# A change to a kernel

A Trainium2 kernel in raw Bass. Each change is traced through the code before it is run; then its result is given, and at the end why.

## The inputs

From the reference program:

~~~python
kernel_name = 'mk_macaron_d1_jaxref_r4_767e16'
_drawn_inputs = setup_inputs
def setup_inputs(seed: int=0):
    np.random.seed(seed)
    _w = jnp.asarray
    def _L0_attn_setup():
        import jax, jax.numpy as jnp
        import numpy as np
        EMBED = 256
        HEADS = 16
        key = jax.random.key(seed)
        ks = jax.random.split(key, 6)
        N, S = (1, 1024)
        half = EMBED // 2
        x = jax.random.normal(ks[0], (N, S, EMBED), dtype=jnp.float32)
        Wq = jax.random.normal(ks[1], (half, half), dtype=jnp.float32) * 0.02
        Wk = jax.random.normal(ks[2], (half, half), dtype=jnp.float32) * 0.02
        Wv = jax.random.normal(ks[3], (half, half), dtype=jnp.float32) * 0.02
        Wo = jax.random.normal(ks[4], (EMBED, half), dtype=jnp.float32) * 0.02
        bo = jnp.zeros((EMBED,), dtype=jnp.float32)
        return {'x': x, 'Wq': Wq, 'Wk': Wk, 'Wv': Wv, 'Wo': Wo, 'bo': bo}
    _L0_attn_in = _L0_attn_setup()
    def _L0_ffn_setup():
        import jax, jax.numpy as jnp
        import numpy as np
        B, N, D = (4, 512, 256)
        SPARSITY = 0.01
        key = jax.random.key(seed)
        k1, k2, k3 = jax.random.split(key, 3)
        x = jax.random.normal(k1, (B, N, D), dtype=jnp.float32)
        spatial = jax.random.normal(k2, (D, D), dtype=jnp.float32) * 0.02
        freq = jnp.fft.fft(spatial, axis=-1)
        k = int(D * SPARSITY)
        mag = jnp.abs(freq)
        kth = jax.lax.top_k(mag, k)[0][:, -1:]
        w_sparse = jnp.where(mag >= kth, freq, 0.0 + 0j)
        bias = jax.random.normal(k3, (D,), dtype=jnp.float32) * 0.01
        return {'x': x, 'w_freq_real': jnp.real(w_sparse).astype(jnp.float32), 'w_freq_imag': jnp.imag(w_sparse).astype(jnp.float32), 'bias': bias}
    _L0_ffn_in = _L0_ffn_setup()
    _d = {'L0_attn_x': _L0_attn_in['x'], 'L0_attn_Wq': _L0_attn_in['Wq'], 'L0_attn_Wk': _L0_attn_in['Wk'], 'L0_attn_Wv': _L0_attn_in['Wv'], 'L0_attn_Wo': _L0_attn_in['Wo'], 'L0_attn_bo': _L0_attn_in['bo'], 'L0_ffn_w_freq_real': _L0_ffn_in['w_freq_real'], 'L0_ffn_w_freq_imag': _L0_ffn_in['w_freq_imag'], 'L0_ffn_bias': _L0_ffn_in['bias']}
    _x0 = _d['L0_attn_x']
    _d['L0_attn_x'] = jax.random.normal(jax.random.fold_in(jax.random.key(seed), 1), (8, 512, 256), dtype=_x0.dtype)
    del _x0
    return _d
def setup_inputs(seed=0):
    import zlib
    import numpy as np
    out = dict(_drawn_inputs(seed))
    spreads = {'L0_attn_bo': (0.0, 0.1)}
    factors = {'L0_attn_Wq': 8.0,
     'L0_attn_Wk': 8.0,
     'L0_attn_Wv': 8.0,
     'L0_attn_Wo': 8.0,
     'L0_ffn_bias': 6.884}
    for name, (base, spread) in spreads.items():
        noise = np.random.default_rng([zlib.crc32(name.encode()), seed]).standard_normal(out[name].shape)
        drawn = base * np.exp(spread * noise) if base else spread * noise
        out[name] = jnp.asarray(drawn.astype(out[name].dtype))
    for name, factor in factors.items():
        out[name] = (out[name] * factor).astype(out[name].dtype)
    return out
~~~

## The kernel

This version passes the check below. Parts that the changes do not touch are left out, as marked.

~~~python
import concourse.bass as bass
from concourse import mybir
from contextlib import ExitStack
F32 = mybir.dt.float32
BF16 = mybir.dt.bfloat16
I32 = mybir.dt.int32
ALU = mybir.AluOpType
ACT = mybir.ActivationFunctionType
AX = mybir.AxisListType
B, S, E = 8, 512, 256
H, Dh = 16, 8
HD = H * Dh
P = 128
T = S // P
C = E // P
PARTS = 3
TERMS = PARTS * PARTS
SROW = TERMS * Dh
ROWS = SROW + PARTS
EPS = 1e-5
SCORE_SCALE = 1.0 / float(E // H) ** 0.5
SAFE_SCORE = 60.0
SAFE_PRODUCT = (SAFE_SCORE / SCORE_SCALE) ** 2 / 1.05
NORM_POWER = -0.5
QUADS = 16
PAIRS = 2 * QUADS
PRING = 4
HALF = E // 2 + 1
COL = 32
DEN = 2 * Dh
PREFIX = {0: ["T1_0", "T1_1"], 1: ["F1_0", "F1_1"], 2: ["F1_2", "F1_3"], 4: ["LT"], 5: ["KT"], 6: ["QT"],
          7: ["V"], 8: ["N"], 9: ["NT"]}
SUFFIX = {3: ["WO_0"], 4: ["WO_1"], 5: ["WO_2"], 6: ["WO_3"], 10: ["T3_0"], 11: ["T3_1"],
          12: ["F2_0"], 13: ["F2_1"], 14: ["F2_2"], 15: ["F2_3"]}
GUARD_SLOT = 10
NORM0_SLOT = 11
NPRE = sum(len(v) for v in PREFIX.values())
NSUF = sum(len(v) for v in SUFFIX.values())
FIRST = [(0, "T1_0", 0), (0, "T1_1", 0), (1, "F1_0", 0), (1, "F1_1", 0), (1, "F1_2", 0), (1, "F1_3", 0),
# ... lines 40 to 42 left out
SUFFIX_LAST = {1: ["WO_0"], 2: ["WO_1"], 3: ["WO_2"], 4: ["WO_3"], 6: ["T3_0"], 7: ["T3_1"],
               8: ["F2_0"], 9: ["F2_1"], 10: ["F2_2"], 12: ["F2_3"]}
LAST = [(0, name, B - 1) for name in ("WO_0", "WO_1", "WO_2", "WO_3")] + \
       [(1, name, B - 1) for name in ("T3_0", "T3_1", "F2_0", "F2_1", "F2_2", "F2_3")]
PROLOGUE, EPILOGUE = -1, B
def static(v):
    return isinstance(v, int)
def ring_base(it):
    if static(it) and it <= 0:
        return 0 if it == PROLOGUE else len(FIRST)
    if static(it) and it == EPILOGUE:
        return ring_base(B - 1) + NSUF
    return it * (NPRE + NSUF) + (NPRE - NSUF)
def jobs_of(it):
    if static(it) and it in (PROLOGUE, EPILOGUE):
        return FIRST if it == PROLOGUE else LAST
    pre, suf = PREFIX, SUFFIX
    if static(it) and it == 0:
        pre, suf = PREFIX_0, {}
    if static(it) and it == B - 1:
        pre, suf = {}, SUFFIX_LAST
    return [job for s in range(QUADS)
            for job in [(s, name, it - 1) for name in suf.get(s, [])] + [(s, name, it + 1) for name in pre.get(s, [])]]
def evac_count(name, b, it):
    if static(b) and (name, b) in [job[1:] for job in FIRST]:
        it = PROLOGUE
    jobs = [job[1:] if static(it) else job[1] for job in jobs_of(it)]
    return ring_base(it) + jobs.index((name, b) if static(it) else name) + 1
def quad_units(s):
    g, par, kt = s // 8, (s % 8) // 4, s % 4
    return g, par, kt, [8 * g + 2 * j + par for j in range(4)]
def build_macaron(nc, x, wq_t, wk_t, wv_t, wo_rows, bo, w_re, w_im, bias, cos_tab, sin_tab, ident_in,
                  head_ones_in, out):
    x_v = x.rearrange("b (p t) e -> b p (t e)", t=T)
    out_v = out.rearrange("b (p t) e -> b p (t e)", t=T)
    q_scr = nc.dram_tensor("q_scr", [HD, PARTS, S], BF16, kind="Internal").ap()
    k_scr = nc.dram_tensor("k_scr", [HD, PARTS, PARTS, S], BF16, kind="Internal").ap()
    ctx = ExitStack()
    with ctx:
        def sb(name, shape, dt=F32):
            return ctx.enter_context(nc.sbuf_tensor(name, shape, dt))
        def sem(name):
            return ctx.enter_context(nc.semaphore(name))
        ident = sb("ident", [P, P])
        head_ones = sb("head_ones", [P, 32], BF16)
        cos_sb = sb("cos_sb", [P, C, HALF])
        sin_sb = sb("sin_sb", [P, C, HALF])
        wre_sb = sb("wre_sb", [P, C, E])
# ... lines 91 to 114 left out
        rstd = [sb(f"rstd{i}", [P, T]) for i in range(3)]
        xT = sb("xT", [P, T, C, P])
        leftT = sb("leftT", [P, S])
        qp = sb("qp", [P, PARTS, S], BF16)
        kp = sb("kp", [P, PARTS, S], BF16)
        rest = sb("rest", [P, S])
        sq_q = sb("sq_q", [P, S], BF16)
        sq_k = sb("sq_k", [P, S], BF16)
        QS = [sb(f"QS{i}", [P, H, S], BF16) for i in range(2)]
        KS = [sb(f"KS{i}", [P, H, S], BF16) for i in range(2)]
        VS = [sb(f"VS{i}", [P, T, H, COL]) for i in range(2)]
        probs = [sb(f"probs{i}", [P, 2, S]) for i in range(PRING)]
        ot_t = sb("ot_t", [P, S // 32, 32])
        recip = sb("recip", [P, S // 32, 2])
        on = sb("on", [P, S // 32, 32])
# ... lines 130 to 133 left out
        worst = sb("worst", [1, 1])
        safe = sb("safe", [1, 1], I32)
        neg_max = sb("neg_max", [P, T, H])
        shift = sb("shift", [H, PARTS, S], BF16)
        shift_rest = sb("shift_rest", [H, S])
        ones_row = sb("ones_row", [H, S], BF16)
        scores = [ctx.enter_context(nc.psum_tensor(f"scores{i}", [P, 2, S], F32)) for i in range(2)]
        ot = [ctx.enter_context(nc.psum_tensor(f"ot{i}", [P, S], F32)) for i in range(2)]
        misc = [ctx.enter_context(nc.psum_tensor(f"misc{i}", [P, S], F32)) for i in range(2)]
# ... lines 143 to 145 left out
        small_loaded = sem("small_loaded")
        x_loaded = [sem(f"x_loaded{i}") for i in range(2)]
        ones_set = sem("ones_set")
        ks_ones = sem("ks_ones")
# ... lines 150 to 155 left out
        evacuated = sem("evacuated")
# ... lines 157 to 163 left out
        qp_step = sem("qp_step")
        kp_step = sem("kp_step")
        sq_done = sem("sq_done")
        x2_begun = sem("x2_begun")
        q_stored = [sem(f"q_stored{g}") for g in range(2)]
        k_stored = [sem(f"k_stored{g}") for g in range(2)]
        rows_loaded = [sem(f"rows_loaded{g}") for g in range(2)]
        guard_step = sem("guard_step")
        shift_zeroed = sem("shift_zeroed")
        waking_set = sem("waking_set")
        max_ready = sem("max_ready")
        max_used = sem("max_used")
        maxT_ready = sem("maxT_ready")
        shift_step = sem("shift_step")
        shift_ready = sem("shift_ready")
        shift_loaded = sem("shift_loaded")
        scores_ready = sem("scores_ready")
        exp_done = sem("exp_done")
        quad_done = sem("quad_done")
# ... lines 183 to 187 left out
        def wait(eng, s, value):
            if static(value) and value <= 0:
                return
            eng.wait_ge(s, value)
        def wait_alone(eng, s, value):
            if not static(value):
                value = eng.to_reg(value)
                eng.wait_ge(ones_set, 1)
            wait(eng, s, value)
        def iterations(eng, body):
            body(0, 0)
            with eng.Fori(1, B - 1, 2) as i:
                body(i, 1)
                body(i + 1, 0)
            body(B - 1, 1)
        def half_bank(bank):
            return bank[:, 0:C * HALF].rearrange("p (c e) -> p c e", c=C)
        def bank_of(n, base):
            return misc[(n + (base if static(base) else 0)) % 2]
        def is_first(it):
            return static(it) and it == 0
        def is_last(it):
            return static(it) and it == B - 1
        @block.sync
        def _(sp):
            def load_x(b, par):
                sp.dma_start(x_in[par][:, :, :].rearrange("p t e -> p (t e)"), x_v[b]).then_inc(x_loaded[par], 16)
            def stack_parts(b, par, it):
                halves = [(g, slice(64 * g, 64 * (g + 1)), slice(8 * g, 8 * (g + 1))) for g in range(2)]
                for g, half, heads in halves:
                    wait_alone(sp, kp_step, 3 * (b + 1))
                    wait_alone(sp, rows_loaded[g], 64 * b)
                    sp.dma_start(k_scr[half].rearrange("r i j s -> r i (j s)"),
                                 kp[half, :, :].rearrange("r j s -> r (j s)").unsqueeze(1)
                                 .to_broadcast([64, PARTS, PARTS * S])).then_inc(k_stored[g], 16)
                    wait_alone(sp, qp_step, 3 * (b + 1))
                    sp.dma_start(q_scr[half], qp[half, :, :]).then_inc(q_stored[g], 16)
                    wait_alone(sp, quad_done, QUADS * (b - 1))
                    wait_alone(sp, k_stored[g], 16 * (b + 1))
                    sp.dma_start(KS[par][0:SROW, heads, :],
                                 k_scr[half].rearrange("(h d) i j s -> (d i j) h s", d=Dh)).then_inc(rows_loaded[g], 16)
                    wait_alone(sp, q_stored[g], 16 * (b + 1))
                    for j in range(PARTS):
                        sp.dma_start(QS[par][j:SROW:PARTS, heads, :],
                                     q_scr[half].rearrange("(h d) i s -> (d i) h s", d=Dh)).then_inc(rows_loaded[g], 16)
            def shift_rows(b, par):
                wait_alone(sp, shift_ready, b + 1)
                for j in range(PARTS):
                    sp.dma_start(QS[par][SROW + j:SROW + j + 1, :, :], shift[:, j, :]).then_inc(shift_loaded, 16)
            def store_out(b, it):
                for i in range(2):
                    wait_alone(sp, evacuated, evac_count(f"F2_{2 * i + 1}", b, it))
                    sp.dma_start(out_v[b][:, 2 * i * E:2 * (i + 1) * E],
                                 x_out[:, 2 * i:2 * i + 2, :].rearrange("p t e -> p (t e)")).then_inc(out_stored, 16)
            def store_last_out(b):
                for t in range(T):
                    sp.wait_ge(evacuated, evac_count(f"F2_{t}", b, EPILOGUE))
                    sp.dma_start(out_v[b][:, t * E:(t + 1) * E], x_out[:, t, :]).then_inc(out_stored, 16)
# ... lines 246 to 249 left out
            sp.dma_start(bias_raw[:, :], bias.partition_broadcast(P)).then_inc(small_loaded, 16)
            sp.dma_start(bo_sb[:, :], bo.partition_broadcast(P)).then_inc(small_loaded, 16)
            sp.dma_start(wo_sb[:, :], wo_rows).then_inc(small_loaded, 16)
            load_x(1, 1)
            sp.wait_ge(ones_set, 1)
            for i in range(2):
                for j in range(PARTS):
                    sp.dma_start(KS[i][SROW + j:SROW + j + 1, :, :], ones_row[:, :]).then_inc(ks_ones, 16)
            stack_parts(0, 0, PROLOGUE)
            def body(it, par):
                if not (static(it) and it + 2 >= B):
                    wait_alone(sp, evacuated, ring_base(it))
                    load_x(it + 2, par)
                if not is_last(it):
                    stack_parts(it + 1, 1 - par, it)
                    shift_rows(it + 1, 1 - par)
                if not is_first(it):
                    store_out(it - 1, it)
# ... lines 268 to 276 left out
        def _(pool):
# ... lines 278 to 285 left out
            def rstd_of(k, count, tiles=slice(0, T)):
                wait_alone(pool, mv_done[k], count)
                nc.gpsimd.tensor_scalar(veps[k][:, tiles], mv[k][:, tiles, 1], EPS, None, ALU.add).then_inc(veps_done[k], 1)
                wait(pool, veps_done[k], count)
                nc.gpsimd.tensor_tensor(rstd[k][:, tiles], veps[k][:, tiles], power[:, tiles], ALU.pow).then_inc(rstd_done[k], 1)
            def add_bias(buf, done, k, count, tiles=slice(0, T)):
                wait(pool, normed[k], count)
                nc.gpsimd.tensor_tensor(buf[:, tiles, :], buf[:, tiles, :],
                                        half_bias[:, :].unsqueeze(1).to_broadcast([P, tiles.stop - tiles.start, E]),
                                        ALU.add).then_inc(done, 1)
            def square(parts, sq, step, b):
                wait(pool, step, 3 * b + 1)
                nc.gpsimd.tensor_tensor(sq[:, :], parts[:, 0, :], parts[:, 0, :], ALU.mult).then_inc(sq_done, 1)
            rstd_of(0, 1)
            pool.wait_ge(small_loaded, 16 * 7)
            nc.gpsimd.tensor_scalar(half_bias[:, :], bias_raw[:, :], 0.5, None, ALU.mult).then_inc(bias_set, 1)
            pool.wait_ge(bias_set, 1)
            add_bias(x_in[0], xb_done, 0, 1)
            rstd_of(1, 1)
# ... lines 305 to 309 left out
            def body(it, par, tail=True):
                if not is_first(it) and not is_last(it):
                    rstd_of(1, it + 2)
                if not is_last(it):
                    square(kp, sq_k, kp_step, it + 1)
                if not is_first(it):
                    rstd_of(2, it)
                if not is_last(it):
                    square(qp, sq_q, qp_step, it + 1)
                if not is_first(it):
                    add_bias(x2, x2b_done, 2, it)
                if tail:
                    rstd_of(0, it + 3)
                    add_bias(x_in[par], xb_done, 0, it + 3)
# ... lines 324 to 334 left out
        def _(act):
            act.dma_start(cos_sb[:, :, :], cos_tab.rearrange("(c p) e -> p c e", p=P)).then_inc(re_loaded, 16)
            act.dma_start(sin_sb[:, :, :], sin_tab.rearrange("(c p) e -> p c e", p=P)).then_inc(im_loaded, 16)
            act.dma_start(ident[:, :], ident_in).then_inc(ident_loaded, 16)
            act.dma_start(head_ones[:, :], head_ones_in).then_inc(small_loaded, 16)
            act.dma_start(wq_sb[:, :], wq_t).then_inc(small_loaded, 16)
            act.dma_start(wk_sb[:, :], wk_t).then_inc(small_loaded, 16)
            act.dma_start(wv_sb[:, :], wv_t).then_inc(small_loaded, 16)
            for piece, bank, copy in ((1, scores[0][:, 0], even[0]), (3, scores[1][:, 0], even[1])):
                act.wait_ge(ffn_mm, piece)
                nc.scalar.copy(copy[:, :, :], half_bank(bank)).then_inc(ffn_copied, 1)
            for piece, bank, copy in ((5, scores[0][:, 0], even[2]), (6, scores[0][:, 1], odd)):
                act.wait_ge(ffn_mm, piece)
                nc.scalar.mul(copy[:, :, :], half_bank(bank), 0.5 / E).then_inc(ffn_copied, 1)
            act.wait_ge(shift_ready, 1)
            for j in range(PARTS):
                act.dma_start(QS[0][SROW + j:SROW + j + 1, :, :], shift[:, j, :]).then_inc(shift_loaded, 16)
            def body(b, par):
                for u in range(PAIRS):
                    wait(act, scores_ready, PAIRS * b + u + 1)
                    wait(act, quad_done, QUADS * b + (u - PRING) // 2 + 1)
                    nc.scalar.activation(probs[u % PRING][:, :, :], scores[u % 2][:, :, :], ACT.Exp,
                                         scale=SCORE_SCALE).then_inc(exp_done, 1)
            iterations(act, body)
        @block.tensor
        def _(pe):
            mm = nc.tensor.matmul
            def spectral(bank, lhsT, rhs):
                for m in range(C):
                    for c in range(C):
                        last = mm(bank[:, m * HALF:(m + 1) * HALF], lhsT[:, c, m * P:(m + 1) * P], rhs[:, c, :],
                                  start=c == 0, stop=c == C - 1)
                last.then_inc(ffn_mm, 1)
            def keep_awake(n, bank=ot[1][:, :]):
                for _ in range(n):
                    mm(bank, waking[:, 0:P], waking[:, :], start=True, stop=True)
# ... lines 371 to 378 left out
            def job(name, n, base, b, it):
                bank = bank_of(n, base)
                def after(done):
                    (wait_alone if name == "NT" else wait)(pe, evacuated, evac_count(done, b, it))
# ... lines 383 to 407 left out
                                  start=True, stop=True)
                elif name == "N":
                    wait_alone(pe, sq_done, 2 * (b + 1))
                    mm(bank[0:32, :], head_ones[:, :], sq_q[:, :], start=True, stop=True)
                    last = mm(bank[32:64, :], head_ones[:, :], sq_k[:, :], start=True, stop=True)
                elif name == "NT":
                    after("N")
                    last = mm(bank[0:1, 0:64], norms[:, :], ident[0:64, 0:64], start=True, stop=True)
                last.then_inc(misc_ready, 1)
            def score_pair(b, par, u):
                g, _, kt, heads = quad_units(u // 2)
                if u in (0, PAIRS // 2):
                    rows_ready(b, g)
                wait(pe, exp_done, PAIRS * b + u - 1)
                for i in range(2):
                    h = heads[2 * (u % 2) + i]
                    last = mm(scores[u % 2][:, i, :], KS[par][0:ROWS, h, kt * P:(kt + 1) * P],
                              QS[par][0:ROWS, h, :], start=True, stop=True)
                last.then_inc(scores_ready, 1)
            def rows_ready(b, g):
                wait(pe, rows_loaded[g], 64 * (b + 1))
                if g == 0:
                    wait(pe, shift_loaded, 48 * (b + 1))
            def value_quad(b, par, s):
                g, p, kt, heads = quad_units(s)
                if s == 0:
                    wait(pe, evacuated, evac_count("V", 0, PROLOGUE) if is_first(b) else ring_base(b))
                if s % 8 == 0:
                    wait(pe, ot_taken, 2 * b + g - 1)
                wait(pe, exp_done, PAIRS * b + 2 * s + 2)
                for j, h in enumerate(heads):
                    last = mm(ot[g][COL * j:COL * (j + 1), :], VS[par][:, kt, h, :],
                              probs[(2 * s + j // 2) % PRING][:, j % 2, :], start=s % 8 == 0, stop=s % 8 == 7)
                last.then_inc(quad_done, 1)
            def maxima(b, par, base):
                wait_alone(pe, guard_step, 3 * (b + 1))
                small = pe.value_load(safe[0:1, 0:1], min_val=0, max_val=1)
                with pe.If(small == 0):
                    wait(pe, evacuated, base)
                    wait(pe, rows_loaded[0], 64 * (b + 1))
                    wait(pe, rows_loaded[1], 64 * (b + 1))
                    for h in range(H):
                        for t in range(T):
                            n = h * T + t
                            if n >= 2:
                                wait(pe, max_used, H * T * b + n - 1)
                            mm(misc[n % 2][:, :], QS[par][0:SROW, h, t * P:(t + 1) * P], KS[par][0:SROW, h, :],
                               start=True, stop=True).then_inc(max_ready, 1)
                    wait(pe, max_used, H * T * (b + 1))
                    for t in range(T):
                        last = mm(misc[0][0:H, t * P:(t + 1) * P], neg_max[:, t, :], ident[:, :], start=True, stop=True)
                    last.then_inc(maxT_ready, 1)
                    wait(pe, shift_step, 3 * b + 2)
                with pe.Else():
                    pe.sem_inc(max_ready, H * T)
                    pe.sem_inc(maxT_ready, 1)
            def run_jobs(it, s, between={}):
                for n, (at, name, b) in enumerate(jobs_of(it)):
                    if at == s:
                        keep_awake(between.get(name, 0))
                        job(name, n, ring_base(it), b, it)
# ... lines 469 to 482 left out
            maxima(0, 0, evac_count("NT", 0, PROLOGUE))
            run_jobs(PROLOGUE, 4)
            keep_awake(4)
            pe.wait_ge(ks_ones, 96)
            score_pair(0, 0, 0)
            score_pair(0, 0, 1)
            def body(it, par):
                for s in range(QUADS):
                    for u in (2 * s + 2, 2 * s + 3):
                        if u < PAIRS:
                            score_pair(it, par, u)
                    if s == QUADS - 1 and not is_last(it):
                        score_pair(it + 1, 1 - par, 0)
                        score_pair(it + 1, 1 - par, 1)
                    value_quad(it, par, s)
                    if s == GUARD_SLOT + 1 and not is_last(it):
                        maxima(it + 1, 1 - par, ring_base(it) + len([1 for job in jobs_of(it) if job[0] <= GUARD_SLOT]))
                    run_jobs(it, s)
# ... lines 501 to 506 left out
        def _(dve):
            def got(n, base):
                wait(dve, misc_ready, base + n + 1)
            def norm_stats(k, src, t, last):
                ins = nc.vector.bn_stats(stats[k][:, t, :], src[:, t, :])
                if last:
                    ins.then_inc(stats_done[k], 1)
            def norm_moments(k, count, tiles=range(T)):
                wait_alone(dve, stats_done[k], count)
                for t in tiles:
                    last = nc.vector.bn_aggr(mv[k][:, t, :], stats[k][:, t, :])
                last.then_inc(mv_done[k], 1)
            def norm_apply(k, src, dst, width, count, tiles=range(T)):
                wait(dve, rstd_done[k], count)
                for t in tiles:
                    last = nc.vector.tensor_scalar(dst[:, t, 0:width], src[:, t, 0:width], mv[k][:, t, 0:1],
                                                   rstd[k][:, t:t + 1], ALU.subtract, ALU.mult)
                last.then_inc(normed[k], 1)
            def norm0_moments(b, par):
                wait(dve, x_loaded[par], 8 * (b - par) + 16)
                for t in range(T):
                    norm_stats(0, x_in[par], t, t == T - 1)
                norm_moments(0, b + 1)
            def norm0(b, par):
                norm0_moments(b, par)
                norm_apply(0, x_in[par], xh, E, b + 1)
            def split(bank, parts, step, b, count):
                wait(dve, rows_loaded[0], 64 * b)
                wait(dve, rows_loaded[1], 64 * b)
                nc.vector.tensor_copy(parts[:, 0, :], bank[:, :]).then_inc(step, 1)
                wait(dve, step, 3 * b + 1)
                nc.vector.tensor_tensor(rest[:, :], bank[:, :], parts[:, 0, :], ALU.subtract).then_inc(evacuated, 1)
                wait(dve, evacuated, count)
                nc.vector.tensor_copy(parts[:, 1, :], rest[:, :]).then_inc(step, 1)
                wait(dve, step, 3 * b + 2)
                nc.vector.tensor_tensor(parts[:, 2, :], rest[:, :], parts[:, 1, :], ALU.subtract).then_inc(step, 1)
            def evacuate(name, n, base, b, par, it):
                bank = bank_of(n, base)
                got(n, base)
                kind, i = name[:2], int(name[-1]) if "_" in name else 0
                tile = bank[:, 0:E]
                if kind in ("T1", "T3"):
                    nc.vector.tensor_copy(xT[:, 2 * i:2 * i + 2, :, :],
                                          bank[:, :].rearrange("p (t c q) -> p t c q", t=2, c=C)).then_inc(evacuated, 1)
                elif kind == "F1":
                    wait(dve, xb_done, b + 1)
                    wait(dve, x2_begun, b - 1)
                    nc.vector.tensor_tensor(x1[par][:, i, :], tile, x_in[par][:, i, :], ALU.add).then_inc(evacuated, 1)
                elif kind == "WO":
                    wait(dve, x2_begun, b + 1)
                    nc.vector.tensor_tensor(x2[:, i, :], tile, x2[:, i, :], ALU.add).then_inc(evacuated, 1)
                elif kind == "F2":
                    wait(dve, x2b_done, b + 1 + (i // 2 if static(it) and it == EPILOGUE else 0))
                    wait(dve, out_stored, 32 * (b + 1))
                    nc.vector.tensor_tensor(x_out[:, i, :], tile, x2[:, i, :], ALU.add).then_inc(evacuated, 1)
                elif name == "LT":
                    nc.vector.tensor_copy(leftT[:, :], bank[:, :]).then_inc(evacuated, 1)
                    if not (static(b) and b == 0):
                        wait(dve, shift_loaded, 48 * b)
                        nc.vector.memset(shift[:, :, :].bitcast(I32), 0).then_inc(shift_zeroed, 1)
                elif name == "QT":
                    split(bank, qp, qp_step, b, base + n + 1)
                elif name == "KT":
                    wait(dve, sq_done, 2 * b)
                    split(bank, kp, kp_step, b, base + n + 1)
                elif name == "V":
                    if not (static(b) and b < 2):
                        wait(dve, quad_done, QUADS * (b - 1))
                    for r in range(2):
                        last = nc.vector.tensor_copy(
                            VS[par][:, :, r::2, Dh * r:Dh * (r + 1)],
                            bank[:, :].rearrange("p (t h r d) -> p t h r d", t=T, r=2, d=Dh)[:, :, :, r, :])
                    last.then_inc(evacuated, 1)
                elif name == "N":
                    nc.vector.reduce_max(norms[:, :], bank[0:64, :], AX.X).then_inc(evacuated, 1)
                elif name == "NT":
                    nc.vector.tensor_copy(norm_row[:, :], bank[0:1, 0:64]).then_inc(evacuated, 1)
                    wait(dve, evacuated, base + n + 1)
                    nc.vector.tensor_tensor(norm_prod[:, :], norm_row[:, 0:H], norm_row[:, 32:32 + H], ALU.mult).then_inc(guard_step, 1)
                    wait(dve, guard_step, 3 * b + 1)
                    nc.vector.reduce_max(worst[:, :], norm_prod[:, :], AX.X).then_inc(guard_step, 1)
                    wait(dve, guard_step, 3 * b + 2)
                    nc.vector.tensor_scalar(safe[:, :], worst[:, :], SAFE_PRODUCT, None, ALU.is_le).then_inc(guard_step, 1)
# ... lines 590 to 603 left out
            def begin_x2(par):
                nc.vector.tensor_tensor(x2[:, :, :], x1[par][:, :, :], bo_sb[:, :].unsqueeze(1).to_broadcast([P, T, E]),
                                        ALU.add).then_inc(x2_begun, 1)
            def guard(b):
# ... lines 608 to 610 left out
                with dve.If(small == 0):
                    for n in range(H * T):
                        wait(dve, max_ready, H * T * b + n + 1)
                        nc.vector.tensor_reduce(neg_max[:, n % T, n // T:n // T + 1], misc[n % 2][:, :], AX.X, ALU.max,
                                                negate=True).then_inc(max_used, 1)
                    wait(dve, maxT_ready, b + 1)
                    bank = misc[0][0:H, :]
                    nc.vector.tensor_copy(shift[:, 0, :], bank).then_inc(shift_step, 1)
                    wait(dve, shift_step, 3 * b + 1)
                    nc.vector.tensor_tensor(shift_rest[:, :], bank, shift[:, 0, :], ALU.subtract).then_inc(shift_step, 1)
                    wait(dve, shift_step, 3 * b + 2)
                    nc.vector.tensor_copy(shift[:, 1, :], shift_rest[:, :]).then_inc(shift_step, 1)
                    wait(dve, shift_step, 3 * b + 3)
                    nc.vector.tensor_tensor(shift[:, 2, :], shift_rest[:, :], shift[:, 1, :], ALU.subtract).then_inc(shift_ready, 1)
                with dve.Else():
                    dve.sem_inc(shift_step, 3)
                    dve.sem_inc(max_used, H * T)
                    dve.sem_inc(shift_ready, 1)
            def run_jobs(it, par, s):
                for n, (at, name, b) in enumerate(jobs_of(it)):
                    if at != s:
                        continue
                    jpar = b % 2 if static(b) else 1 - par
                    evacuate(name, n, ring_base(it), b, jpar, it)
                    kind = name[:2]
                    if kind not in ("F1", "WO") or (static(it) and it == EPILOGUE):
                        continue
                    k, src = (1, x1[jpar]) if kind == "F1" else (2, x2)
                    i = int(name[-1])
                    for t in ([i - 1] if i else []) + ([i] if i == T - 1 else []):
                        wait(dve, evacuated, evac_count(f"{kind}_{t}", b, it))
                        norm_stats(k, src, t, t == T - 1)
                    if i == T - 1:
                        norm_moments(k, b + 1)
                        if kind == "F1" and not (static(it) and it == PROLOGUE):
                            norm_apply(1, src, lh, HD, b + 1)
            def last_suffix():
                b, jobs, base = B - 1, [job[1] for job in LAST], ring_base(EPILOGUE)
                def take(name):
                    evacuate(name, jobs.index(name), base, b, b % 2, EPILOGUE)
# ... lines 651 to 662 left out
            def fold(dst, cosines, sines, low, high, pieces, copies):
                dve.wait_ge(ffn_mm, pieces)
                dve.wait_ge(ffn_copied, copies)
                nc.vector.tensor_tensor(dst[:, :, 0:HALF], cosines[:, :, :], sines, low).then_inc(ffn_summed, 1)
                nc.vector.tensor_tensor(dst[:, :, HALF:E], cosines[:, :, HALF - 2:0:-1], sines[:, :, HALF - 2:0:-1],
                                        high).then_inc(ffn_summed, 1)
# ... lines 669 to 686 left out
            def body(it, par, tail=True):
                for s in range(QUADS):
                    if s == 0 and not is_first(it):
                        normalize(it - 1, 1)
                    run_jobs(it, par, s)
                    if s == (5 if is_last(it) else 7) and not is_first(it):
                        norm_apply(2, x2, xh, E, it)
                    if s == 9:
                        normalize(it, 0)
                    if s == 0 and not is_first(it):
                        begin_x2(1 - par)
                    if s == GUARD_SLOT and not is_last(it):
                        guard(it + 1)
                    if s == NORM0_SLOT and tail:
                        norm0(it + 2, par)
# ... lines 702 to 711 left out
def kernel(L0_attn_x, L0_attn_Wq, L0_attn_Wk, L0_attn_Wv, L0_attn_Wo, L0_attn_bo,
# ... lines 713 to 719 left out
        g, j, par = h // 8, (h % 8) // 2, h % 2
        r = COL * j + DEN * g + Dh * par
        wo_rows[r:r + Dh, :] = wo[:, h * Dh:(h + 1) * Dh].T
    angle = 2.0 * np.pi * (np.outer(np.arange(E), np.arange(HALF)) % E) / E
    head_ones = np.zeros((P, 32), np.float32)
    head_ones[np.arange(P), np.arange(P) // Dh] = 1.0
    import ml_dtypes
    arrays = {
        "x": np.ascontiguousarray(L0_attn_x),
        "wq_t": np.ascontiguousarray(np.asarray(L0_attn_Wq).T),
        "wk_t": np.ascontiguousarray(np.asarray(L0_attn_Wk).T),
        "wv_t": np.ascontiguousarray(np.asarray(L0_attn_Wv).T),
        "wo_rows": wo_rows,
        "bo": np.ascontiguousarray(L0_attn_bo),
# ... lines 734 to 742 left out
    args = [nc.dram_tensor(n, a.shape, mybir.dt.from_np(a.dtype), kind="ExternalInput").ap()
            for n, a in arrays.items()]
    out = nc.dram_tensor("out", (B, S, E), F32, kind="ExternalOutput").ap()
# ... lines 746 to 749 left out
~~~

## The check

Each version is built for the chip and then run in the instruction-level simulator with its race detector on. The run must end, and the outputs must be finite and agree with the reference within bounds. A version can fail by a data race, a semaphore race, a deadlock, NaN or inf, wrong values, a read of memory that it has not written, or a refusal by the build. The simulator fills memory that was never written with NaN and refuses most reads of bytes that still belong to an earlier tile.

## Change 1, to the kernel above

~~~diff
--- before.py
+++ after.py
@@ -2,6 +2,7 @@
 from concourse import mybir
 from contextlib import ExitStack
 F32 = mybir.dt.float32
+F32R = mybir.dt.float32r
 BF16 = mybir.dt.bfloat16
 I32 = mybir.dt.int32
 ALU = mybir.AluOpType
@@ -13,10 +14,13 @@
 P = 128
 T = S // P
 C = E // P
-PARTS = 3
+PARTS = 2
 TERMS = PARTS * PARTS
 SROW = TERMS * Dh
 ROWS = SROW + PARTS
+SIDES = 2
+SIDE = P // SIDES
+HEADS = H // SIDES
 EPS = 1e-5
 SCORE_SCALE = 1.0 / float(E // H) ** 0.5
 SAFE_SCORE = 60.0
@@ -71,12 +75,15 @@
 def quad_units(s):
     g, par, kt = s // 8, (s % 8) // 4, s % 4
     return g, par, kt, [8 * g + 2 * j + par for j in range(4)]
+def place(h):
+    g, a, side, par = h // 8, (h % 8) // 4, (h % 4) // 2, h % 2
+    return side, 4 * g + 2 * a + par
 def build_macaron(nc, x, wq_t, wk_t, wv_t, wo_rows, bo, w_re, w_im, bias, cos_tab, sin_tab, ident_in,
                   head_ones_in, out):
     x_v = x.rearrange("b (p t) e -> b p (t e)", t=T)
     out_v = out.rearrange("b (p t) e -> b p (t e)", t=T)
-    q_scr = nc.dram_tensor("q_scr", [HD, PARTS, S], BF16, kind="Internal").ap()
-    k_scr = nc.dram_tensor("k_scr", [HD, PARTS, PARTS, S], BF16, kind="Internal").ap()
+    q_scr = nc.dram_tensor("q_scr", [PARTS, Dh, H, S], F32, kind="Internal").ap()
+    k_scr = nc.dram_tensor("k_scr", [H, Dh, PARTS, S], F32, kind="Internal").ap()
     ctx = ExitStack()
     with ctx:
         def sb(name, shape, dt=F32):
@@ -84,7 +91,7 @@
         def sem(name):
             return ctx.enter_context(nc.semaphore(name))
         ident = sb("ident", [P, P])
-        head_ones = sb("head_ones", [P, 32], BF16)
+        head_ones = sb("head_ones", [P, 2, 32], BF16)
         cos_sb = sb("cos_sb", [P, C, HALF])
         sin_sb = sb("sin_sb", [P, C, HALF])
         wre_sb = sb("wre_sb", [P, C, E])
@@ -115,13 +122,12 @@
         rstd = [sb(f"rstd{i}", [P, T]) for i in range(3)]
         xT = sb("xT", [P, T, C, P])
         leftT = sb("leftT", [P, S])
-        qp = sb("qp", [P, PARTS, S], BF16)
-        kp = sb("kp", [P, PARTS, S], BF16)
-        rest = sb("rest", [P, S])
+        qp = sb("qp", [P, PARTS, S])
+        kp = sb("kp", [P, PARTS, S])
         sq_q = sb("sq_q", [P, S], BF16)
         sq_k = sb("sq_k", [P, S], BF16)
-        QS = [sb(f"QS{i}", [P, H, S], BF16) for i in range(2)]
-        KS = [sb(f"KS{i}", [P, H, S], BF16) for i in range(2)]
+        QS = [sb(f"QS{i}", [P, HEADS, S]) for i in range(2)]
+        KS = [sb(f"KS{i}", [P, HEADS, S]) for i in range(2)]
         VS = [sb(f"VS{i}", [P, T, H, COL]) for i in range(2)]
         probs = [sb(f"probs{i}", [P, 2, S]) for i in range(PRING)]
         ot_t = sb("ot_t", [P, S // 32, 32])
@@ -134,9 +140,8 @@
         worst = sb("worst", [1, 1])
         safe = sb("safe", [1, 1], I32)
         neg_max = sb("neg_max", [P, T, H])
-        shift = sb("shift", [H, PARTS, S], BF16)
-        shift_rest = sb("shift_rest", [H, S])
-        ones_row = sb("ones_row", [H, S], BF16)
+        shift = sb("shift", [H, PARTS, S])
+        ones_row = sb("ones_row", [HEADS, S])
         scores = [ctx.enter_context(nc.psum_tensor(f"scores{i}", [P, 2, S], F32)) for i in range(2)]
         ot = [ctx.enter_context(nc.psum_tensor(f"ot{i}", [P, S], F32)) for i in range(2)]
         misc = [ctx.enter_context(nc.psum_tensor(f"misc{i}", [P, S], F32)) for i in range(2)]
@@ -165,8 +170,8 @@
         kp_step = sem("kp_step")
         sq_done = sem("sq_done")
         x2_begun = sem("x2_begun")
-        q_stored = [sem(f"q_stored{g}") for g in range(2)]
-        k_stored = [sem(f"k_stored{g}") for g in range(2)]
+        q_stored = sem("q_stored")
+        k_stored = sem("k_stored")
         rows_loaded = [sem(f"rows_loaded{g}") for g in range(2)]
         guard_step = sem("guard_step")
         shift_zeroed = sem("shift_zeroed")
@@ -213,27 +218,38 @@
             def load_x(b, par):
                 sp.dma_start(x_in[par][:, :, :].rearrange("p t e -> p (t e)"), x_v[b]).then_inc(x_loaded[par], 16)
             def stack_parts(b, par, it):
-                halves = [(g, slice(64 * g, 64 * (g + 1)), slice(8 * g, 8 * (g + 1))) for g in range(2)]
-                for g, half, heads in halves:
-                    wait_alone(sp, kp_step, 3 * (b + 1))
-                    wait_alone(sp, rows_loaded[g], 64 * b)
-                    sp.dma_start(k_scr[half].rearrange("r i j s -> r i (j s)"),
-                                 kp[half, :, :].rearrange("r j s -> r (j s)").unsqueeze(1)
-                                 .to_broadcast([64, PARTS, PARTS * S])).then_inc(k_stored[g], 16)
-                    wait_alone(sp, qp_step, 3 * (b + 1))
-                    sp.dma_start(q_scr[half], qp[half, :, :]).then_inc(q_stored[g], 16)
-                    wait_alone(sp, quad_done, QUADS * (b - 1))
-                    wait_alone(sp, k_stored[g], 16 * (b + 1))
-                    sp.dma_start(KS[par][0:SROW, heads, :],
-                                 k_scr[half].rearrange("(h d) i j s -> (d i j) h s", d=Dh)).then_inc(rows_loaded[g], 16)
-                    wait_alone(sp, q_stored[g], 16 * (b + 1))
-                    for j in range(PARTS):
-                        sp.dma_start(QS[par][j:SROW:PARTS, heads, :],
-                                     q_scr[half].rearrange("(h d) i s -> (d i) h s", d=Dh)).then_inc(rows_loaded[g], 16)
+                wait_alone(sp, evacuated, evac_count("KT", b, it))
+                wait_alone(sp, rows_loaded[0], 128 * b)
+                wait_alone(sp, rows_loaded[1], 128 * b)
+                sp.dma_start(k_scr.rearrange("h d j s -> (h d) j s"), kp[:, :, :]).then_inc(k_stored, 16)
+                wait_alone(sp, evacuated, evac_count("QT", b, it))
+                sp.dma_start(q_scr.rearrange("i d h s -> (d h) i s"), qp[:, :, :]).then_inc(q_stored, 16)
+                wait_alone(sp, quad_done, QUADS * (b - 1))
+                for g in range(2):
+                    slots = slice(4 * g, 4 * (g + 1))
+                    if g == 0:
+                        wait_alone(sp, k_stored, 16 * (b + 1))
+                    for side in range(SIDES):
+                        heads = slice(HEADS * side + 4 * g, HEADS * side + 4 * (g + 1))
+                        for i in range(PARTS):
+                            first = SIDE * side + PARTS * Dh * i
+                            sp.dma_start(KS[par][first:first + PARTS * Dh, slots, :],
+                                         k_scr[heads].rearrange("h d j s -> (d j) h s")).then_inc(rows_loaded[g], 16)
+                    if g == 0:
+                        wait_alone(sp, q_stored, 16 * (b + 1))
+                    for side in range(SIDES):
+                        heads = slice(HEADS * side + 4 * g, HEADS * side + 4 * (g + 1))
+                        for j in range(PARTS):
+                            first = SIDE * side + j
+                            sp.dma_start(QS[par][first:first + SROW:PARTS, slots, :],
+                                         q_scr[:, :, heads, :].rearrange("i d h s -> (i d) h s")).then_inc(rows_loaded[g], 16)
             def shift_rows(b, par):
                 wait_alone(sp, shift_ready, b + 1)
-                for j in range(PARTS):
-                    sp.dma_start(QS[par][SROW + j:SROW + j + 1, :, :], shift[:, j, :]).then_inc(shift_loaded, 16)
+                for side in range(SIDES):
+                    for j in range(PARTS):
+                        row = SIDE * side + SROW + j
+                        sp.dma_start(QS[par][row:row + 1, :, :],
+                                     shift[HEADS * side:HEADS * (side + 1), j, :]).then_inc(shift_loaded, 16)
             def store_out(b, it):
                 for i in range(2):
                     wait_alone(sp, evacuated, evac_count(f"F2_{2 * i + 1}", b, it))
@@ -253,8 +269,10 @@
             load_x(1, 1)
             sp.wait_ge(ones_set, 1)
             for i in range(2):
-                for j in range(PARTS):
-                    sp.dma_start(KS[i][SROW + j:SROW + j + 1, :, :], ones_row[:, :]).then_inc(ks_ones, 16)
+                for side in range(SIDES):
+                    for j in range(PARTS):
+                        row = SIDE * side + SROW + j
+                        sp.dma_start(KS[i][row:row + 1, :, :], ones_row[:, :]).then_inc(ks_ones, 16)
             stack_parts(0, 0, PROLOGUE)
             def body(it, par):
                 if not (static(it) and it + 2 >= B):
@@ -294,7 +312,7 @@
                                         half_bias[:, :].unsqueeze(1).to_broadcast([P, tiles.stop - tiles.start, E]),
                                         ALU.add).then_inc(done, 1)
             def square(parts, sq, step, b):
-                wait(pool, step, 3 * b + 1)
+                wait(pool, step, b + 1)
                 nc.gpsimd.tensor_tensor(sq[:, :], parts[:, 0, :], parts[:, 0, :], ALU.mult).then_inc(sq_done, 1)
             rstd_of(0, 1)
             pool.wait_ge(small_loaded, 16 * 7)
@@ -336,7 +354,7 @@
             act.dma_start(cos_sb[:, :, :], cos_tab.rearrange("(c p) e -> p c e", p=P)).then_inc(re_loaded, 16)
             act.dma_start(sin_sb[:, :, :], sin_tab.rearrange("(c p) e -> p c e", p=P)).then_inc(im_loaded, 16)
             act.dma_start(ident[:, :], ident_in).then_inc(ident_loaded, 16)
-            act.dma_start(head_ones[:, :], head_ones_in).then_inc(small_loaded, 16)
+            act.dma_start(head_ones[:, :, :], head_ones_in).then_inc(small_loaded, 16)
             act.dma_start(wq_sb[:, :], wq_t).then_inc(small_loaded, 16)
             act.dma_start(wk_sb[:, :], wk_t).then_inc(small_loaded, 16)
             act.dma_start(wv_sb[:, :], wv_t).then_inc(small_loaded, 16)
@@ -347,8 +365,11 @@
                 act.wait_ge(ffn_mm, piece)
                 nc.scalar.mul(copy[:, :, :], half_bank(bank), 0.5 / E).then_inc(ffn_copied, 1)
             act.wait_ge(shift_ready, 1)
-            for j in range(PARTS):
-                act.dma_start(QS[0][SROW + j:SROW + j + 1, :, :], shift[:, j, :]).then_inc(shift_loaded, 16)
+            for side in range(SIDES):
+                for j in range(PARTS):
+                    row = SIDE * side + SROW + j
+                    act.dma_start(QS[0][row:row + 1, :, :],
+                                  shift[HEADS * side:HEADS * (side + 1), j, :]).then_inc(shift_loaded, 16)
             def body(b, par):
                 for u in range(PAIRS):
                     wait(act, scores_ready, PAIRS * b + u + 1)
@@ -408,8 +429,8 @@
                                   start=True, stop=True)
                 elif name == "N":
                     wait_alone(pe, sq_done, 2 * (b + 1))
-                    mm(bank[0:32, :], head_ones[:, :], sq_q[:, :], start=True, stop=True)
-                    last = mm(bank[32:64, :], head_ones[:, :], sq_k[:, :], start=True, stop=True)
+                    mm(bank[0:32, :], head_ones[:, 1, :], sq_q[:, :], start=True, stop=True)
+                    last = mm(bank[32:64, :], head_ones[:, 0, :], sq_k[:, :], start=True, stop=True)
                 elif name == "NT":
                     after("N")
                     last = mm(bank[0:1, 0:64], norms[:, :], ident[0:64, 0:64], start=True, stop=True)
@@ -421,13 +442,15 @@
                 wait(pe, exp_done, PAIRS * b + u - 1)
                 for i in range(2):
                     h = heads[2 * (u % 2) + i]
-                    last = mm(scores[u % 2][:, i, :], KS[par][0:ROWS, h, kt * P:(kt + 1) * P],
-                              QS[par][0:ROWS, h, :], start=True, stop=True)
+                    side, slot = place(h)
+                    rows = slice(SIDE * side, SIDE * side + ROWS)
+                    last = mm(scores[u % 2][:, i, :], KS[par][rows, slot, kt * P:(kt + 1) * P].bitcast(F32R),
+                              QS[par][rows, slot, :].bitcast(F32R), start=True, stop=True)
                 last.then_inc(scores_ready, 1)
             def rows_ready(b, g):
-                wait(pe, rows_loaded[g], 64 * (b + 1))
+                wait(pe, rows_loaded[g], 128 * (b + 1))
                 if g == 0:
-                    wait(pe, shift_loaded, 48 * (b + 1))
+                    wait(pe, shift_loaded, 64 * (b + 1))
             def value_quad(b, par, s):
                 g, p, kt, heads = quad_units(s)
                 if s == 0:
@@ -444,20 +467,21 @@
                 small = pe.value_load(safe[0:1, 0:1], min_val=0, max_val=1)
                 with pe.If(small == 0):
                     wait(pe, evacuated, base)
-                    wait(pe, rows_loaded[0], 64 * (b + 1))
-                    wait(pe, rows_loaded[1], 64 * (b + 1))
-                    for h in range(H):
+                    wait(pe, rows_loaded[0], 128 * (b + 1))
+                    wait(pe, rows_loaded[1], 128 * (b + 1))
+                    for m in range(H):
+                        rows = slice(SIDE * (m // HEADS), SIDE * (m // HEADS) + SROW)
                         for t in range(T):
-                            n = h * T + t
+                            n = m * T + t
                             if n >= 2:
                                 wait(pe, max_used, H * T * b + n - 1)
-                            mm(misc[n % 2][:, :], QS[par][0:SROW, h, t * P:(t + 1) * P], KS[par][0:SROW, h, :],
-                               start=True, stop=True).then_inc(max_ready, 1)
+                            mm(misc[n % 2][:, :], QS[par][rows, m % HEADS, t * P:(t + 1) * P].bitcast(F32R),
+                               KS[par][rows, m % HEADS, :].bitcast(F32R), start=True, stop=True).then_inc(max_ready, 1)
                     wait(pe, max_used, H * T * (b + 1))
                     for t in range(T):
                         last = mm(misc[0][0:H, t * P:(t + 1) * P], neg_max[:, t, :], ident[:, :], start=True, stop=True)
                     last.then_inc(maxT_ready, 1)
-                    wait(pe, shift_step, 3 * b + 2)
+                    wait(pe, shift_ready, b + 1)
                 with pe.Else():
                     pe.sem_inc(max_ready, H * T)
                     pe.sem_inc(maxT_ready, 1)
@@ -483,7 +507,7 @@
             maxima(0, 0, evac_count("NT", 0, PROLOGUE))
             run_jobs(PROLOGUE, 4)
             keep_awake(4)
-            pe.wait_ge(ks_ones, 96)
+            pe.wait_ge(ks_ones, 128)
             score_pair(0, 0, 0)
             score_pair(0, 0, 1)
             def body(it, par):
@@ -530,16 +554,13 @@
             def norm0(b, par):
                 norm0_moments(b, par)
                 norm_apply(0, x_in[par], xh, E, b + 1)
-            def split(bank, parts, step, b, count):
-                wait(dve, rows_loaded[0], 64 * b)
-                wait(dve, rows_loaded[1], 64 * b)
-                nc.vector.tensor_copy(parts[:, 0, :], bank[:, :]).then_inc(step, 1)
-                wait(dve, step, 3 * b + 1)
-                nc.vector.tensor_tensor(rest[:, :], bank[:, :], parts[:, 0, :], ALU.subtract).then_inc(evacuated, 1)
-                wait(dve, evacuated, count)
-                nc.vector.tensor_copy(parts[:, 1, :], rest[:, :]).then_inc(step, 1)
-                wait(dve, step, 3 * b + 2)
-                nc.vector.tensor_tensor(parts[:, 2, :], rest[:, :], parts[:, 1, :], ALU.subtract).then_inc(step, 1)
+            def split(bank, parts, step, b):
+                wait(dve, rows_loaded[0], 128 * b)
+                wait(dve, rows_loaded[1], 128 * b)
+                nc.vector.tensor_copy(parts[:, 0, :].bitcast(F32R), bank[:, :]).then_inc(step, 1)
+                wait(dve, step, b + 1)
+                nc.vector.tensor_tensor(parts[:, 1, :].bitcast(F32R), bank[:, :], parts[:, 0, :],
+                                        ALU.subtract).then_inc(evacuated, 1)
             def evacuate(name, n, base, b, par, it):
                 bank = bank_of(n, base)
                 got(n, base)
@@ -562,13 +583,13 @@
                 elif name == "LT":
                     nc.vector.tensor_copy(leftT[:, :], bank[:, :]).then_inc(evacuated, 1)
                     if not (static(b) and b == 0):
-                        wait(dve, shift_loaded, 48 * b)
+                        wait(dve, shift_loaded, 64 * b)
                         nc.vector.memset(shift[:, :, :].bitcast(I32), 0).then_inc(shift_zeroed, 1)
                 elif name == "QT":
-                    split(bank, qp, qp_step, b, base + n + 1)
+                    split(bank, qp, qp_step, b)
                 elif name == "KT":
                     wait(dve, sq_done, 2 * b)
-                    split(bank, kp, kp_step, b, base + n + 1)
+                    split(bank, kp, kp_step, b)
                 elif name == "V":
                     if not (static(b) and b < 2):
                         wait(dve, quad_done, QUADS * (b - 1))
@@ -615,15 +636,12 @@
                                                 negate=True).then_inc(max_used, 1)
                     wait(dve, maxT_ready, b + 1)
                     bank = misc[0][0:H, :]
-                    nc.vector.tensor_copy(shift[:, 0, :], bank).then_inc(shift_step, 1)
-                    wait(dve, shift_step, 3 * b + 1)
-                    nc.vector.tensor_tensor(shift_rest[:, :], bank, shift[:, 0, :], ALU.subtract).then_inc(shift_step, 1)
-                    wait(dve, shift_step, 3 * b + 2)
-                    nc.vector.tensor_copy(shift[:, 1, :], shift_rest[:, :]).then_inc(shift_step, 1)
-                    wait(dve, shift_step, 3 * b + 3)
-                    nc.vector.tensor_tensor(shift[:, 2, :], shift_rest[:, :], shift[:, 1, :], ALU.subtract).then_inc(shift_ready, 1)
+                    nc.vector.tensor_copy(shift[:, 0, :].bitcast(F32R), bank).then_inc(shift_step, 1)
+                    wait(dve, shift_step, b + 1)
+                    nc.vector.tensor_tensor(shift[:, 1, :].bitcast(F32R), bank, shift[:, 0, :],
+                                            ALU.subtract).then_inc(shift_ready, 1)
                 with dve.Else():
-                    dve.sem_inc(shift_step, 3)
+                    dve.sem_inc(shift_step, 1)
                     dve.sem_inc(max_used, H * T)
                     dve.sem_inc(shift_ready, 1)
             def run_jobs(it, par, s):
@@ -721,13 +739,20 @@
         r = COL * j + DEN * g + Dh * par
         wo_rows[r:r + Dh, :] = wo[:, h * Dh:(h + 1) * Dh].T
     angle = 2.0 * np.pi * (np.outer(np.arange(E), np.arange(HALF)) % E) / E
-    head_ones = np.zeros((P, 32), np.float32)
-    head_ones[np.arange(P), np.arange(P) // Dh] = 1.0
+    heads = np.empty(H, np.int64)
+    for h in range(H):
+        side, slot = place(h)
+        heads[HEADS * side + slot] = h
+    by_head = (heads[:, None] * Dh + np.arange(Dh)[None, :]).ravel()
+    by_dim = (heads[None, :] * Dh + np.arange(Dh)[:, None]).ravel()
+    head_ones = np.zeros((P, 2, 32), np.float32)
+    head_ones[np.arange(P), 0, np.arange(P) // Dh] = 1.0
+    head_ones[np.arange(P), 1, np.arange(P) % H] = 1.0
     import ml_dtypes
     arrays = {
         "x": np.ascontiguousarray(L0_attn_x),
-        "wq_t": np.ascontiguousarray(np.asarray(L0_attn_Wq).T),
-        "wk_t": np.ascontiguousarray(np.asarray(L0_attn_Wk).T),
+        "wq_t": np.ascontiguousarray(np.asarray(L0_attn_Wq)[by_dim].T),
+        "wk_t": np.ascontiguousarray(np.asarray(L0_attn_Wk)[by_head].T),
         "wv_t": np.ascontiguousarray(np.asarray(L0_attn_Wv).T),
         "wo_rows": wo_rows,
         "bo": np.ascontiguousarray(L0_attn_bo),
~~~

### Trace

1. Hunks in diff order, no judgement.
   - Constants: `F32R`; `PARTS` 3→2, so `SROW` = 4·8 = 32 and `ROWS` = 34; `SIDE` = 64; `HEADS` = 8.
   - `place(h)`; `q_scr` and `k_scr` become F32 with new shapes.
   - Tiles: `head_ones` [P,2,32]; `qp`, `kp` F32; `rest`, `shift_rest` gone; `QS`, `KS` [P,8,S] F32; `shift`, `ones_row` F32.
   - Semaphores: single `q_stored`, `k_stored`.
   - SP: `stack_parts`, `shift_rows`, the ones rows. Pool: `square` waits `b + 1`. ACT: `head_ones` load and batch-0 shift rows.
   - PE: `N`, `score_pair`, `rows_ready`, `maxima`, `ks_ones`.
   - DVE: `split`, LT wait, QT/KT calls, `guard`. Host: permuted Wq/Wk, `head_ones`.

2. Is the head placement a bijection? With h = 8g+4a+2side+par, the slot is 4g+2a+par, in 0..7. h=0→(0,0), h=2→(1,0), h=4→(0,2), h=15→(1,7). All 16 pairs occur once. A group g occupies slots 4g..4g+3 on both sides, which is what `slots` and `heads = slice(HEADS * side + 4 * g, ...)` select.

3. Host order against scratch layout. `by_head` puts position m, dim d at partition 8m+d, matching `k_scr.rearrange("h d j s -> (h d) j s")`. `by_dim` puts it at 16d+m, matching `"i d h s -> (d h) i s"`. Strides: d is H·S and h is S, so they merge. On loads, `(d j)` has strides 1024 and 512, and `(i d)` has 65536 and 8192 = H·S; both merge even with `heads` sliced. Each transfer has three dims, with F32 on both sides, so no cast is asked of an SP-issued DMA.

4. Do KS and QS rows pair up? KS row 64·side+16i+2d+j holds k part j, dim d. QS from `first = SIDE * side + j`, step 2, puts (i d) at row 64·side+2(8i+d)+j. Both equal 16i+2d+j. For side 1, j=1 the slice is 65:97:2, rows 65..95, sixteen rows. The partition step is in dim 0. All four products are formed once.

5. Row 32, 33 and 96, 97: KS gets ones, QS gets `shift[HEADS * side:..., j, :]`, position m = 8·side+slot. Rows 34..63 and 98..127 stay unwritten, but `rows` is 0:34 or 64:98. Maxima reads 0:32 or 64:96. Nothing unwritten is read.

6. Counts. `rows_loaded[g]` per batch: 2 sides × (2+2) DMAs × 16 = 128, matching every `128 *`. `shift_loaded`: 4×16 = 64, ACT for batch 0 and SP later. `ks_ones`: 2·2·2·16 = 128. `k_stored`, `q_stored`: 16 each. All waits ask for full batches. Batch b+1's store waits `rows_loaded` at 128(b+1) first, so no partial counts mix.

7. Is the stored data complete? SP formerly waited `kp_step, 3 * (b + 1)`; it now waits `evac_count("KT", b, it)`. The evacuated increment is on the write of part 1, and DVE reached it only after `wait(dve, step, b + 1)`, so part 0 is complete too. b=0 uses the prologue; b=1 has static tuples; a middle trip uses name lookup plus `ring_base(it)`. Lines 40 and 41, which complete `FIRST`, are left out, but `evac_count("NT", 0, PROLOGUE)` already depends on the same sequence.

8. Could DVE overwrite `kp` while still in use? `rows_loaded` at 128b includes loads issued after `k_stored` and `q_stored` reached 16b, so stores are over. Pool's reads: KT waits `sq_done, 2 * b`, and QT follows KT (slots 5 and 6). Closed by those waits. The DRAM rewrite is closed likewise by the two `rows_loaded` waits before the stores.

9. g=1 loads have no stored wait of their own. SP issues in program order after it passed the g=0 waits, and each waits a full completion count. Closed.

10. KS/QS reuse: for b=2, `quad_done` ≥ 16 means batch 0's quads are done, after its exps and scores. For b=0 and 1 the value is ≤ 0 or never restrictive, with fresh buffers. A dynamic b gives a real count.

11. `split` lost its trailing waits. Those ordered reads of `rest` and of part 1; neither read exists now. The only read-after-write, `parts[:, 0, :]`, has `wait(dve, step, b + 1)`. One PSUM input, SBUF output. Bank release comes from the second read. Pool's `square` needs only part 0, complete at step b+1.

12. Guard with small == 0: the shift copy raises `shift_step` to b+1, the subtract raises `shift_ready`. PE formerly waited `3 * b + 2` for the last bank read; the last bank read is now the subtract, and PE waits `shift_ready, b + 1`. The Else branch adds 1 to each. Neither side waits on the other in a cycle: `maxT_ready` comes before the copy. Three lines of `guard` are left out, unchanged.

13. Does the reordered norm check hold? q position is p % 16, from `head_ones[:, 1, :]`; k position is p // 8, from `[:, 0, :]`. Both give position m, so the elementwise product pairs equal heads. In maxima `neg_max[:, n % T, n // T]` also indexes m, and its transpose lands on row m of `shift`. Consistent.

14. Two row tiles in one bank? In `score_pair`, heads[0], heads[1] are sides 0 and 1, so the matmuls may overlap. The Trainium skill's PSUM page says different row tiles writing one bank at once collide. Outputs are `scores[u % 2][:, i, :]`, each 512 fp32 = 2 KiB, so i=0 and i=1 are separate banks. In maxima the side changes between n=31 (`misc[1]`) and n=32 (`misc[0]`); n=33 waits `max_used` ≥ 32. Closed. Start partition 64 is among the legal 0/32/64/96 and 34 rows fit within 64.

15. F32R legality and precision. Both operands are bitcast together, same width, output fp32 in one bank. Split parts are written through F32R, and the second part keeps the residual, so the four products should retain nearly full precision. The DMAs carry these bits unchanged. KS and QS are filled by F32 DMAs, though, and ones by a memset not shown; whether the builder demands an F32R-typed direct producer is something the Trainium skill does not say. No printed line shows a refusal.

16. Is `ones_row` suitable? Its writer is left out. The shift adds one value per query across keys, so softmax is insensitive to a small common scale there.

17. Space per partition: qp+kp +2048, rest −2048, shift +1024, shift_rest −2048, ones_row +1024, head_ones +64; QS and KS stay 16 KiB each. Net +64 bytes.

18. LT zeroing: waits `shift_loaded, 64 * b`, all four DMAs of the previous batch, then zeroes through I32. `worst`, `safe` and `guard_step` counts of 3 per batch are untouched.

19. Weighing: no fault is established. The riskiest new access is the pair of row-tiled F32R matmuls at partitions 0 and 64; separate banks by index `i` close its collision. The SP read of `kp` is closed by the KT count. The remaining doubt is an F32R rule of the builder or its rounding. The forecast is a pass.

Verdict before the run: it passes the check (chance of passing: 80 in 100).

### Result

The version passed the check. It also gave the right result on a Trainium2 chip.

## Why change 1 passed

A near version failed with a semaphore race:

~~~text
SemaphoreRace: PE (I-1453) waits for semaphore $107 ks_ones >= 96, which can be met by SP (I-61) (incremented it to 16), SP (I-62) (incremented it to 32), SP (I-63) (incremented it to 48), SP (I-64) (incremented it to 64), SP (I-65) (incremented it to 80), SP (I-66) (incremented it to 96) and also by SP (I-63) (incremented it to 48), SP (I-64) (incremented it to 64), SP (I-65) (incremented it to 80), SP (I-66) (incremented it to 96), SP (I-67) (incremented it to 112), SP (I-68) (incremented it to 128): on hardware the wait may pass after either.
~~~

From that version to this one:

~~~diff
--- before.py
+++ after.py
@@ -508,5 +508,5 @@
             run_jobs(PROLOGUE, 4)
             keep_awake(4)
-            pe.wait_ge(ks_ones, 96)
+            pe.wait_ge(ks_ones, 128)
             score_pair(0, 0, 0)
             score_pair(0, 0, 1)
~~~

The place that could most easily have broken is the count guarding the ones rows of `KS`. With `PARTS = 2` and the new `side` loop, the loading code issues 2 buffers × 2 sides × 2 parts = 8 DMAs, each with `.then_inc(ks_ones, 16)`, 128 in all. The old loop issued 2 × 3 = 6, or 96. The tensor engine's `pe.wait_ge(ks_ones, 128)` stands just before `score_pair(0, 0, 0)`, which reads `KS[par][rows, ...]` with the ones rows included, and 128 is reached only when all eight DMAs have completed.

The near version kept `pe.wait_ge(ks_ones, 96)`. Its message lists SP I-61 to I-68, and says that the wait can be met by I-61 to I-66, or by a set that includes I-67 and I-68 without I-61 and I-62. In loop order I-61 and I-62 are likely the ones rows of `KS[0]` on side 0, which the first scores read, while I-65 to I-68 fill `KS[1]`.

The deciding rule comes from the DMA page of the Trainium skill and agrees with the message: DMAs of one issuing engine are not ordered in completion, and only the full count means that all data has landed. Stale rows on a chip under the 96 wait are not run.

The trace in hindsight. The forecast was right. Step 6 decided it: "`ks_ones`: 2·2·2·16 = 128" recounts correctly, matches the eight DMAs I-61 to I-68, and equals the wait. It did not say why a lower count would be unsafe. The result settles the doubt of step 15: the build accepted `F32R` matmul operands filled by DMA, and the values, `F32R` rounding included, stayed within the bounds. The chip run also gave the right result with the matmuls at partitions 0 and 64 of step 14. Step 7 leaned partly on the left-out rest of `FIRST`, step 12 on unchanged left-out lines of `guard`, and step 16 on a left-out writer of `ones_row`.

To carry over. When a change alters how many DMAs increment one semaphore, recount them over every loop and compare with the wait before the first read. A wait below the total of DMAs already in flight can be met by later ones while an earlier one has not landed, unless the later ones are ordered after the wait or after the DMAs that it counts.
